# A change to a kernel

A Trainium2 kernel in raw Bass. Each change is traced through the code before it is run; then its result is given, and at the end why.

## The inputs

From the reference program:

~~~python
kernel_name = 'mk_conv_seq_d2_conv_nhwc768_r4_d220d0'
~~~

The reference program's inputs, by name, type and shape:

~~~text
x: float32 [4, 16, 16, 192]
L0_conv_ln1_g: float32 [192]
L0_conv_ln1_b: float32 [192]
L0_conv_qkv_w: float32 [192, 576]
L0_conv_qkv_b: float32 [576]
L0_conv_proj_w: float32 [192, 192]
L0_conv_proj_b: float32 [192]
L0_conv_rel_pos_h: float32 [27, 16]
L0_conv_rel_pos_w: float32 [27, 16]
L0_conv_ln2_g: float32 [192]
L0_conv_ln2_b: float32 [192]
L0_conv_fc1_w: float32 [192, 768]
L0_conv_fc1_b: float32 [768]
L0_conv_fc2_w: float32 [768, 192]
L0_conv_fc2_b: float32 [192]
L1_conv_w1: float32 [2, 8, 24, 24]
L1_conv_b1: float32 [2, 8, 24]
L1_conv_w2: float32 [2, 8, 24, 24]
L1_conv_b2: float32 [2, 8, 24]
~~~

## The kernel

This version passes the check below. Parts that the changes do not touch are left out, as marked.

~~~python
from contextlib import ExitStack
import concourse.bass as bass
from concourse import mybir
import numpy as np
F32 = mybir.dt.float32
F32R = mybir.dt.float32r
ALU = mybir.AluOpType
ACT = mybir.ActivationFunctionType
AX = mybir.AxisListType
B, H, W, C = 4, 16, 16, 192
NH, HD, WS = 12, 16, 14
MLP = 768
EPS = 1e-6
CF = C // 2
NT = B * H * W // 128
HH = NH // 2
WIN = WS * WS
HWIN = WIN // 2
GC = B * WIN
QB, QR, QN = GC, GC + 128, GC + 256
PADB = (WS - 2) * WS
PADR = WS * (WS - 2) + (WS - 2) * 2
KB, KPB = GC, GC + 112
KR = KPB + PADB
KPR = KR + 128
KN = KPR + PADR
BIG = 1e30
NB = 8
BS = C // NB
SHRINK = 0.01
NW = 9
CAS = C + 2
# ... lines 33 to 39 left out
    def key(col, kh, kw):
        for part in range(2):
            k[64 + 2 * kh + part, col] = 1
            k[96 + 2 * kw + part, col] = 1
# ... lines 44 to 116 left out
def bank_order():
    count, place = [0] * 8, {}
    def add(key, bank):
        place[key] = (bank, count[bank])
        count[bank] += 1
    turn = [0]
    def rotate(keys):
        for key in keys:
            add(key, turn[0] % 8)
            turn[0] += 1
# ... lines 127 to 138 left out
    for h in range(NH):
        for u in range(6):
            add(("S", h, u), u % 2)
            add(("E", h, u), 2 + u % 2)
        add(("pvg", h), 4 + h % 2)
        if h % 2 == 0:
            add(("pvw", h // 2), 6)
        add(("mx", h), 7)
        if h == 8:
            add("f1c", 6)
    for n in range(2):
        for u in range(2):
            add(("eT", u, n), u)
    add(("wT", 0), 0)
    turn[0] = 1
    rotate([("wT", 1), ("eT", 0, 2), ("eT", 1, 2)])
    rotate([("oT", f, bp) for bp in (2, 0, 1) for f in range(2)])
    rotate([("pr", n) for n in range(4)])
    rotate(["w2T", "b2w", "w2p"])
    rotate([("mT", 0, f) for f in range(2)])
    rotate([("f1", 0, m) for m in range(4)])
    rotate([("mT", 1, f) for f in range(2)])
    rotate([("f1", 0, m) for m in range(4, 6)] + [("f1", 1, m) for m in range(6)])
    rotate([("f2", n) for n in range(4)])
    rotate([("fa", n, f) for n in range(4) for f in range(2)])
    rotate([("fb", n) for n in range(4)])
    rotate([("fc", f, p) for f in range(2) for p in range(2)])
    rotate([("m1", f, x, p) for f in range(2) for x in range(2) for p in range(2)])
    rotate([("m2", n) for n in range(3)])
    rotate([("ia", f, n) for n in range(3) for f in range(2)])
    rotate([("ib", n) for n in range(4)])
    rotate([("ic", n) for n in range(4)])
    return place
def build(nc, a):
    place = bank_order()
    ctx = ExitStack()
    with ctx:
        def sb(name, shape, dt=F32):
            return ctx.enter_context(nc.sbuf_tensor(name, shape, dt))
        def sem(name):
            return ctx.enter_context(nc.semaphore(name))
        bank = [ctx.enter_context(nc.psum_tensor(f"bank{i}", [128, 512], F32)) for i in range(8)]
        bank_full = [sem(f"bank_full{i}") for i in range(8)]
        bank_free = [sem(f"bank_free{i}") for i in range(8)]
        def ps(key):
            return bank[place[key][0]]
        def filled(key):
            return bank_full[place[key][0]]
        def emptied(key):
            return bank_free[place[key][0]]
        def is_full(key):
            return bank_full[place[key][0]], place[key][1] + 1
        def is_read(key):
            return bank_free[place[key][0]], place[key][1] + 1
        def is_free(key):
            return bank_free[place[key][0]], place[key][1]
        ident = sb("ident", [128, 128])
# ... lines 196 to 198 left out
        ln2 = sb("ln2", [CF, 2, 2])
        bqkv = sb("bqkv", [CF, 6])
        bk4 = sb("bk4", [CF, 2])
        bv = sb("bv", [128, C])
        pb = sb("pb", [128, C])
        f2b = sb("f2b", [128, C])
        f1b = sb("f1b", [128, 6])
        f1s = sb("f1s", [128, 6])
        stats = sb("stats", [128, 2, NT, 6])
        mv = sb("mv", [128, 2, NT, 2])
        veps = sb("veps", [128, 2, NT])
        mhalf = sb("mhalf", [128, NT])
        rstd = sb("rstd", [128, 2, NT])
        wproj = sb("wproj", [CF, 2, C])
        with ExitStack() as early:
            wqkv = early.enter_context(nc.sbuf_tensor("wqkv", [CF, 2, 3 * C], F32))
            relpos = early.enter_context(nc.sbuf_tensor("relpos", [2 * WS - 1, 2, HH, HD], F32))
# ... lines 216 to 221 left out
        b2r = sb("b2r", [128, 2, C])
        NOP, NOK = 4, 5
        Q_STEPS = [(0, 0), (0, 1), (0, 2)]
        K_STEPS = [(0, 3), (0, 4), (0, 5)]
        R_STEPS = [(1, 0), (1, 1), (1, 2), (1, 3)]
        W_STEPS = [(8, 3), (9, 3), (10, 3), (11, 3)]
        W_BIAS = (NH, 2)
        AHEAD = 2
        negmax = sb("negmax", [128, 2, 10])
        negmax2 = sb("negmax2", [128, 2, 20])
        maxg = sb("maxg", [16, 2, HWIN], F32R)
        maxw = sb("maxw", [4, 2, 128], F32R)
        def raw(t):
            return t.bitcast(F32)
        ARENA = 33440
        arena = sb("arena", [128, ARENA])
        with ExitStack() as scores:
            qop = scores.enter_context(nc.sbuf_tensor("qop", [128, NOP, QN], F32R))
            kop = scores.enter_context(nc.sbuf_tensor("kop", [128, NOK, KN], F32R))
        with ExitStack() as mlp:
            h2t = mlp.enter_context(nc.sbuf_tensor("h2t", [CF, 2, 2, 1024], F32R))
# ... lines 243 to 276 left out
        wf1_raw, = layout((CF, (2, MLP), F32))
# ... lines 278 to 281 left out
        (on, onw, rden, rdenw, ot, x1, x1b, x1n, gl) = layout(
            (HWIN, (2, B, C), F32),
            (128, (2, C), F32),
            (HWIN, (2, NH, B), F32),
            (128, (NH, 2), F32),
            (CF, (2, 1024), F32),
# ... lines 288 to 304 left out
        def over(at, rows, a, b):
            return later[0:rows, at:at + a * b].rearrange("p (a b) -> p a b", a=a)
# ... lines 307 to 317 left out
        y2 = xt
        res = x1n
# ... lines 320 to 327 left out
        late_in = sem("late_in")
        wf1_in = sem("wf1_in")
# ... lines 330 to 360 left out
        y2_in = sem("y2_in")
# ... lines 362 to 366 left out
        fb_kept = sem("fb_kept")
# ... lines 368 to 370 left out
        out_stored = sem("out_stored")
# ... lines 372 to 374 left out
        GROUPS = [(0, 2 * WIN), (2 * WIN, 4 * WIN), (GC, QN)]
        def win(t, piece, b0, nb):
            if piece == "G":
                return t[:, b0 * WIN:(b0 + nb) * WIN].rearrange("p (b h w) -> p b h w", b=nb, h=WS)
            if piece == "B":
                return t[:, QB + b0 * 28:QB + (b0 + nb) * 28].rearrange("p (b h w) -> p b h w", b=nb, h=2)
            return t[:, QR + b0 * 32:QR + (b0 + nb) * 32].rearrange("p (b h w) -> p b h w", b=nb, h=H)
        def nat(t, piece, nb):
            v = t.rearrange("p (b h w) -> p b h w", b=nb, h=H)
            return {"G": v[:, :, 0:WS, 0:WS], "B": v[:, :, WS:H, 0:WS], "R": v[:, :, :, WS:W]}[piece]
# ... lines 385 to 403 left out
        def _(sp):
# ... lines 405 to 416 left out
            def second_product_over(h):
                sp.wait_ge(*is_full(("E", h, 4)))
                sp.wait_ge(*is_full(("E", h, 5)))
            def load_q(h):
                f, j = h // HH, h % HH
                if h >= NOP:
                    second_product_over(h - NOP)
                for g in range(3):
                    sp.wait_ge(*is_read(("q", f, g)))
                for part in range(2):
                    src = q2[HD * j:HD * (j + 1), f, part, None, :].to_broadcast([HD, 2, QN])
                    sp.dma_start(raw(qop[32 * part:32 * part + 32, h % NOP]), raw(src)).then_inc(q_loaded[h % NOP], 16)
            def load_k(h):
                f, j = h // HH, h % HH
                if h >= NOK:
                    second_product_over(h - NOK)
                for g in range(3):
                    sp.wait_ge(*is_read(("k", f, g)))
                sp.wait_ge(k_padded, 2 * (f + 1))
                for copy in range(2):
                    sp.dma_start(raw(kop[32 * copy:32 * copy + 32, h % NOK]),
                                 raw(k2[HD * j:HD * (j + 1), f])).then_inc(k_loaded[h % NOK], 16)
            def load_maxima(h):
                sp.wait_ge(*is_read(("mx", h)))
                sp.dma_start(raw(qop[126:128, h % NOP, 0:GC]), raw(maxg[:, h % 2])).then_inc(max_loaded[h % 2], 16)
                sp.dma_start(raw(qop[126:128, h % NOP, QB:QN]), raw(maxw[:, h % 2])).then_inc(max_loaded[h % 2], 16)
            for h in range(NH):
# ... lines 444 to 450 left out
                if h == HH + 1:
                    for i in range(NOP):
                        sp.wait_ge(r_loaded[i], 32 * len(range(i, HH, NOP)))
                    sp.dma_start(wf1_raw, a["fc1_w"].rearrange("(f p) n -> p f n", f=2)).then_inc(wf1_in, 16)
            for h in range(NH - AHEAD, NH):
                load_maxima(h)
            for n in range(4):
                sp.wait_ge(*is_read(("f2", n)))
                sp.dma_start(sd[:, 2 * n:2 * n + 2], y[:, 2 * n:2 * n + 2]).then_inc(y_stored, 16)
            sp.wait_ge(y_stored, 64)
            sw = scratch.rearrange("b h w c -> (b h) w c")
            sp.dma_start(y2[0:64, :, :], sw[:, 0:8, :]).then_inc(y2_in, 16)
            sp.dma_start(y2[64:128, 0, :], sw[:, 8, :]).then_inc(y2_in, 16)
            for j in range(1, 8):
                sp.dma_start(y2[64:128, j, :], sw[:, W - j, :]).then_inc(y2_in, 16)
            od = a["out"].rearrange("b h w c -> (b h) w c")
            for n in range(4):
                sp.wait_ge(*is_read(("ic", n)))
                sp.dma_start(od[:, 2 * n:2 * n + 2, :], res[0:64, 2 * n:2 * n + 2, :]).then_inc(out_stored, 16)
                for j in (2 * n, 2 * n + 1):
                    sp.dma_start(od[:, W - j if j else 8, :], res[64:128, j, :]).then_inc(out_stored, 16)
            sp.wait_ge(out_stored, 16 * 12)
        @block.gpsimd
        def _(pool):
            pool.dma_start(bqkv[:], a["qkv_b"].rearrange("(f p) -> p f", p=CF), allow_slow_non_contiguous=True).then_inc(bqkv_in, 16)
            pool.dma_start(bv[:], a["qkv_b"][2 * C:3 * C].partition_broadcast(128)).then_inc(bv_in, 16)
            nc.gpsimd.memset(mhalf[:], -0.5).then_inc(set_up, 1)
            nc.gpsimd.memset(h1t[:, :, QB + 112:QR], 0.0).then_inc(set_up, 1)
            for f in range(2):
                nc.gpsimd.memset(raw(relc[:, f, :, :, QB + 112:QR]), 0.0).then_inc(set_up, 1)
            nc.gpsimd.memset(negmax[:], 0.0).then_inc(set_up, 1)
            pool.wait_ge(set_up, 5)
            for i in range(2):
# ... lines 484 to 486 left out
            def halves(row):
                return row.rearrange("n o -> (n o)").rearrange("(f p) -> p f", p=CF)
# ... lines 489 to 555 left out
        def normalised(eng, key, f, bp, into):
            eng.wait_ge(*is_full(key))
            for piece in "GBR":
                ins = into(win(h1t[:, f], piece, 2 * bp, 2), nat(ps(key)[0:CF, :], piece, 2))
            ins.then_inc(emptied(key), 1)
        def outputs_read(eng, copy, f, bp):
            key = ("oT", f, bp)
            eng.wait_ge(*is_full(key))
            if bp < 2:
                ins = copy(nat(ot[:, f, 512 * bp:512 * bp + 512], "G", 2),
                           ps(key)[0:CF, 0:2 * WIN].rearrange("p (b h w) -> p b h w", b=2, h=WS))
            else:
                copy(nat(ot[:, f], "B", B), ps(key)[0:CF, 0:112].rearrange("p (b h w) -> p b h w", b=B, h=2))
                ins = copy(nat(ot[:, f], "R", B),
                           ps(key)[0:CF, 128:256].rearrange("p (b h w) -> p b h w", b=B, h=H))
            ins.then_inc(emptied(key), 1)
        def fa_read(eng, copy, n, f):
            key = ("fa", n, f)
            eng.wait_ge(*is_full(key))
            src = ps(key)[0:CF, 0:400].rearrange("p (t m) -> p t m", t=2)
            dst = ya[:, f].rearrange("p (m g) -> p m g", m=16)[:, :, 16 * n:16 * n + 16]
            copy(dst.rearrange("p m (t h) -> p t m h", t=2),
                 src[:, :, 0:128].rearrange("p t (m h) -> p t m h", m=16))
            dst = an[:, f].rearrange("p (v g) -> p v g", v=NW)[:, :, 16 * n:16 * n + 16]
            copy(dst.rearrange("p v (t h) -> p t v h", t=2),
                 src[:, :, 128:200].rearrange("p t (v h) -> p t v h", v=NW)).then_inc(emptied(key), 1)
        def ia_read(eng, copy, n, f):
            key = ("ia", f, n)
            eng.wait_ge(*is_full(key))
            dst = iv[:, f].rearrange("p (m g) -> p m g", m=16)
            if n < 2:
                copy(dst[:, :, 28 * n:28 * n + 28].rearrange("p m (t g) -> p t m g", t=2),
                     ps(key)[0:CF, 0:448].rearrange("p (t m g) -> p t m g", t=2, m=16)).then_inc(emptied(key), 1)
            else:
                copy(dst[:, :, 56:64],
                     ps(key)[0:CF, 0:128].rearrange("p (m g) -> p m g", m=16)).then_inc(emptied(key), 1)
        def pair(key):
            return ps(key)[:, 0:2 * CAS].rearrange("p (j c) -> p j c", j=2)
        def k_places(key, f, g, part):
            c0, c1 = GROUPS[g]
            src = ps(key)[0:CF, 0:c1 - c0]
            if g < 2:
                return k2[:, f, part, c0:c1], src
            dst = k2[:, f, part, KB:KB + 2 * (KR - KB)].rearrange("p (g c) -> p g c", g=2)[:, :, 0:128]
            return dst, src.rearrange("p (g c) -> p g c", g=2)
        @block.scalar
        def _(act):
# ... lines 603 to 618 left out
            def rel_high(f, axis, p):
                key = ("rel", f, axis, p)
                act.wait_ge(*is_full(key))
                for src, dst in rel_pieces(axis, ps(key)[0:84, :], p, relc[:, f, axis, 0]):
                    ins = nc.scalar.copy(dst, src)
                ins.then_inc(r_high, 1)
# ... lines 625 to 639 left out
            def k_high_part(f, g):
                key = ("k", f, g)
                act.wait_ge(*is_full(key))
                dst, src = k_places(key, f, g, 0)
                nc.scalar.activation(dst, src, ACT.Identity, bias=bk4[:, f:f + 1]).then_inc(k_high, 1)
# ... lines 645 to 687 left out
                            nc.scalar.activation(dst[0:r1, m % 2, 128:384], src[0:r1, 128:384],
                                                 ACT.Exp).then_inc(emptied(key), 1)
                    if u == 1 and 0 <= m - 1 < NH:
                        key = ("pvg", m - 1)
                        act.wait_ge(*is_full(key))
                        nc.scalar.copy(ev[:, m - 1], ps(key)[:, 0:WIN]).then_inc(emptied(key), 1)
            for bp in (2, 0, 1):
                outputs_read(act, nc.scalar.copy, 0, bp)
            act.wait_ge(*is_full("w2T"))
            nc.scalar.copy(w2t.rearrange("p x f c -> p (x f c)"), ps("w2T")[0:CF, 0:4 * CF]).then_inc(emptied("w2T"), 1)
            act.wait_ge(late_in, 15 * 16)
            def h2_high_part(bp):
                for f in range(2):
                    key = ("mT", bp, f)
                    act.wait_ge(*is_full(key))
                    nc.scalar.copy(h2t[:, 0, f, 512 * bp:512 * bp + 512], ps(key)[0:CF, :]).then_inc(h2_high, 1)
            h2_high_part(0)
            act.wait_ge(*is_read("f1c"))
            for n in range(2):
                for m in range(6):
                    if (n, m) == (0, 4):
                        h2_high_part(1)
                    key = ("f1", n, m)
                    act.wait_ge(*is_full(key))
                    nc.scalar.activation(gl[:, m, 512 * n:512 * n + 512], ps(key)[:, :], ACT.Gelu,
                                         bias=f1s[:, m:m + 1]).then_inc(emptied(key), 1)
            for n in range(4):
                fa_read(act, nc.scalar.copy, n, 0)
            for n in range(4):
                key = ("fb", n)
                act.wait_ge(*is_full(key))
                nc.scalar.copy(fbp[:, 2 * n:2 * n + 2], pair(key)[:, :, 0:C]).then_inc(fb_kept, 1)
            for f in range(2):
                for x in range(2):
                    for p in range(2):
                        key = ("m1", f, x, p)
                        act.wait_ge(*is_full(key))
                        c0, c1 = ((0, 252), (252, 576))[p]
                        nc.scalar.activation(o1[:, x, f, c0:c1], ps(key)[0:CF, 0:c1 - c0], ACT.Relu,
                                             bias=b1c[:, x, f:f + 1]).then_inc(emptied(key), 1)
            for n in range(3):
# ... lines 729 to 734 left out
        def _(dve):
            def norm_stats(ln, i, src):
                for t in range(4 * i, 4 * i + 4):
                    ins = nc.vector.bn_stats(stats[:, ln, t], src[:, t])
                ins.then_inc(stats_done, 1)
                dve.wait_ge(stats_done, 2 * ln + i + 1)
                for t in range(4 * i, 4 * i + 4):
                    ins = nc.vector.bn_aggr(mv[:, ln, t], stats[:, ln, t])
                ins.then_inc(mean_done, 1)
                dve.wait_ge(mean_done, 2 * ln + i + 1)
                nc.vector.tensor_scalar(veps[:, ln, 4 * i:4 * i + 4], mv[:, ln, 4 * i:4 * i + 4, 1], EPS, None,
                                        ALU.add).then_inc(veps_done, 1)
# ... lines 747 to 777 left out
            def rel_low(f, axis, p):
                key = ("rel", f, axis, p)
                dve.wait_ge(r_high, 4 * f + 2 * axis + p + 1)
                part = ps(key)[0:84, :]
                for (src, low), (_, high) in zip(rel_pieces(axis, part, p, relc[:, f, axis, 1]),
                                                 rel_pieces(axis, part, p, relc[:, f, axis, 0])):
                    ins = nc.vector.tensor_tensor(low, src, high.bitcast(F32), ALU.subtract)
                ins.then_inc(emptied(key), 1)
            def q_low(f, g):
                key, (c0, c1) = ("q", f, g), GROUPS[g]
                dve.wait_ge(q_high, 3 * f + g + 1)
                nc.vector.scalar_tensor_tensor(q2[:, f, 1, c0:c1], ps(key)[0:CF, 0:c1 - c0], bqkv[:, f:f + 1],
                                               q2[:, f, 0, c0:c1].bitcast(F32), ALU.add,
                                               ALU.subtract).then_inc(emptied(key), 1)
            def k_low(f, g):
                key = ("k", f, g)
                dve.wait_ge(k_high, 3 * f + g + 1)
                dst, src = k_places(key, f, g, 1)
                high, _ = k_places(key, f, g, 0)
                nc.vector.scalar_tensor_tensor(dst, src, bk4[:, f:f + 1], high.bitcast(F32), ALU.add,
                                               ALU.subtract).then_inc(emptied(key), 1)
# ... lines 799 to 807 left out
            def values(n):
                key = ("v", n)
                dve.wait_ge(*is_full(key))
                rows, tiles = (HWIN, 2) if n < 4 else ((112, 1), (128, 1))[n - 4]
                t = 2 * n if n < 4 else 4 + n
                nc.vector.tensor_tensor(
                    vaug[0:rows, t:t + tiles, :, 0:HD],
                    ps(key)[0:rows, 0:tiles * C].rearrange("p (t h d) -> p t h d", t=tiles, h=NH),
                    bv[0:rows, None].to_broadcast([rows, tiles, C]).rearrange("p t (h d) -> p t h d", h=NH),
                    ALU.add).then_inc(emptied(key), 1)
            recips = [0]
            def over_sums(key, src, rd, dst):
                dve.wait_ge(*is_full(key))
                nc.vector.reciprocal(rd, src[:, :, :, HD]).then_inc(rden_done, 1)
                recips[0] += 1
                dve.wait_ge(rden_done, recips[0])
                nc.vector.tensor_tensor(dst, src[:, :, :, 0:HD], rd[:, :, :, None].to_broadcast(list(dst.shape)),
                                        ALU.mult).then_inc(emptied(key), 1)
            def tokens_g(u, n):
                key = ("eT", u, n)
                over_sums(key, ps(key)[0:HWIN, :].rearrange("p (h b d) -> p h b d", h=4, b=B),
                          rden[:, u, 4 * n:4 * n + 4],
                          on[:, u].rearrange("p b (h d) -> p h b d", h=NH)[:, 4 * n:4 * n + 4])
            def tokens_w(n):
                key, hs = ("wT", n), (8, 4)[n]
                over_sums(key, ps(key)[:, 0:64 * hs].rearrange("p (h g d) -> p h g d", h=hs, g=2),
                          rdenw[:, 8 * n:8 * n + hs],
                          onw.rearrange("p g (h d) -> p h g d", h=NH)[:, 8 * n:8 * n + hs])
# ... lines 836 to 838 left out
            for n in range(NH + 3):
                for u in range(6):
# ... lines 841 to 856 left out
                    if (n, u) in W_STEPS:
                        c, x = divmod(W_STEPS.index((n, u)), 2)
                        dve.wait_ge(wf1_high, W_STEPS.index((n, u)) + 1)
                        cols = slice(MLP // 2 * x, MLP // 2 * (x + 1))
                        nc.vector.scalar_tensor_tensor(wf1[:, 1, c, cols], wf1_raw[:, c, cols], ln2[:, c, 0:1],
                                                       wf1[:, 0, c, cols].bitcast(F32), ALU.mult,
                                                       ALU.subtract).then_inc(wf1_split, 1)
                    if (n, u) == W_BIAS:
                        dve.wait_ge(*is_full("f1c"))
                        nc.vector.tensor_tensor(f1s[:], ps("f1c")[:, 0:6], f1b[:], ALU.add).then_inc(emptied("f1c"), 1)
                    if u == 1 and 4 <= n <= NH + 2 and n % 2 == 0:
                        i = (n - 4) // 2
                        key = ("pvw", i)
                        dve.wait_ge(*is_full(key))
# ... lines 871 to 893 left out
            def residual(n):
                key = ("pr", n)
                dve.wait_ge(*is_full(key))
                nc.vector.tensor_tensor(x1[:, 2 * n:2 * n + 2], ps(key)[:, 0:2 * C].rearrange("p (t c) -> p t c", t=2),
                                        xt[:, 2 * n:2 * n + 2], ALU.add).then_inc(emptied(key), 1)
            def x1_normalised(i):
                dve.wait_ge(rstd_done, 3 + i)
                for t in range(4 * i, 4 * i + 4):
                    ins = nc.vector.tensor_scalar(x1n[:, t], x1[:, t], mv[:, 1, t, 0:1], rstd[:, 1, t:t + 1],
                                                  ALU.subtract, ALU.mult)
                ins.then_inc(x1n_done, 1)
            def h2_low_part(bp):
                for f in range(2):
                    key = ("mT", bp, f)
                    dve.wait_ge(h2_high, 2 * bp + f + 1)
                    nc.vector.tensor_tensor(h2t[:, 1, f, 512 * bp:512 * bp + 512], ps(key)[0:CF, :],
                                            h2t[:, 0, f, 512 * bp:512 * bp + 512].bitcast(F32),
                                            ALU.subtract).then_inc(emptied(key), 1)
            residual(0)
            residual(1)
            dve.wait_ge(*is_read(("pr", 0)))
            dve.wait_ge(*is_read(("pr", 1)))
            norm_stats(1, 0, x1)
            residual(2)
            x1_normalised(0)
            residual(3)
            dve.wait_ge(late_in, 15 * 16)
            h2_low_part(0)
            dve.wait_ge(*is_read(("pr", 2)))
            dve.wait_ge(*is_read(("pr", 3)))
            norm_stats(1, 1, x1)
            x1_normalised(1)
            dve.wait_ge(*is_full("w2p"))
            dve.wait_ge(wps_done, 1)
            nc.vector.tensor_tensor(wab[:, 0], ps("w2p")[0:CF, 0:2 * CF].rearrange("p (f c) -> p f c", f=2),
                                    wbd[:, 1, 0], ALU.add)
            nc.vector.tensor_tensor(wab[:, 1], ps("w2p")[0:CF, 2 * CF:4 * CF].rearrange("p (f c) -> p f c", f=2),
                                    wps[:], ALU.add).then_inc(emptied("w2p"), 1)
            dve.wait_ge(*is_full("b2w"))
            dve.wait_ge(bsum_done, 1)
            nc.vector.tensor_tensor(bs, ps("b2w")[:, 0:C], bsum, ALU.add).then_inc(emptied("b2w"), 1)
            h2_low_part(1)
            dve.wait_ge(x1b_done, NT)
            for n in range(4):
                key = ("f2", n)
                dve.wait_ge(*is_full(key))
                nc.vector.tensor_tensor(y[:, 2 * n:2 * n + 2], ps(key)[:, 0:2 * C].rearrange("p (t c) -> p t c", t=2),
                                        x1b[:, 2 * n:2 * n + 2], ALU.add).then_inc(emptied(key), 1)
            for n in range(4):
                fa_read(dve, nc.vector.tensor_copy, n, 1)
            for n in range(4):
                key = ("fb", n)
                dve.wait_ge(fb_kept, n + 1)
                nc.vector.tensor_copy(fbf[:, 2 * n:2 * n + 2], pair(key)[:, :, C:0:-1]).then_inc(emptied(key), 1)
            for f in range(2):
                for p, (c0, c1) in enumerate(((0, 512), (512, 576))):
                    key = ("fc", f, p)
                    dve.wait_ge(*is_full(key))
                    nc.vector.tensor_copy(dk[:, f, c0:c1], ps(key)[0:CF, 0:c1 - c0]).then_inc(emptied(key), 1)
            for n in range(3):
# ... lines 954 to 960 left out
                nc.vector.tensor_scalar(sc[0:rows, t], sm[0:rows, t], -SHRINK, SHRINK, ALU.max,
                                        ALU.min).then_inc(clipped, 1)
                dve.wait_ge(clipped, n + 1)
                nc.vector.tensor_tensor(ss[0:rows, t], sm[0:rows, t], sc[0:rows, t], ALU.subtract).then_inc(shrunk, 1)
            for n in range(3):
                ia_read(dve, nc.vector.tensor_copy, n, 1)
            for n in (1, 3):
                key = ("ib", n)
                dve.wait_ge(*is_full(key))
                nc.vector.tensor_copy(ibq[:, 2 * n:2 * n + 2], pair(key)).then_inc(emptied(key), 1)
            dve.wait_ge(y2_in, 9 * 16)
            for n in range(4):
                key = ("ic", n)
                dve.wait_ge(*is_full(key))
                nc.vector.scalar_tensor_tensor(res[:, 2 * n:2 * n + 2],
                                               ps(key)[:, 0:2 * C].rearrange("p (t c) -> p t c", t=2),
                                               1.0 / (B * H * W * C), y2[:, 2 * n:2 * n + 2], ALU.mult,
                                               ALU.add).then_inc(emptied(key), 1)
        @block.tensor
        def _(pe):
            mm = nc.tensor.matmul
            pe.wait_ge(small_in, 48)
            for bp in range(2):
                pe.wait_ge(xn_done, bp + 1)
                for f in range(2):
                    key = ("hT", bp, f)
                    for t in range(4):
                        ins = nc.tensor.transpose(ps(key)[0:CF, 128 * t:128 * t + 128],
                                                  xn[:, 4 * bp + t, CF * f:CF * f + CF], ident[:])
                    ins.then_inc(filled(key), 1)
            pe.wait_ge(rel_in, 48)
            for ax in range(2):
# ... lines 993 to 997 left out
            def rel(f, axis, p):
                pe.wait_ge(q_high, 3 * (f + 1))
                pe.wait_ge(*is_read(("relp", axis)))
                qb = qf[:, f].rearrange("p (b h w) -> p b h w", b=B, h=H)
                key = ("rel", f, axis, p)
                pe.wait_ge(*is_free(key))
                for i in range(8):
                    r = 8 * p + i
                    rhs = qb[:, :, r, :] if axis == 0 else qb[:, :, :, r]
                    ins = mm(ps(key)[0:84, 64 * i:64 * i + 64], relw[:, axis, r % WS], rhs, start=True, stop=True)
                ins.then_inc(filled(key), 1)
            def values(n):
                key = ("v", n)
                pe.wait_ge(*is_free(key))
                spans = [(HWIN * (2 * n + t), HWIN) for t in range(2)] if n < 4 else [((QB, 112), (QR, 128))[n - 4]]
                for t, (c0, rows) in enumerate(spans):
                    for c in range(2):
                        ins = mm(ps(key)[0:rows, C * t:C * t + C], h1t[:, c, c0:c0 + rows], wqkv[:, c, 2 * C:3 * C],
                                 start=c == 0, stop=c == 1)
                ins.then_inc(filled(key), 1)
            def product(name, f, g):
                key, (c0, c1), x = (name, f, g), GROUPS[g], "qk".index(name)
                pe.wait_ge(*is_free(key))
                if name == "k":
                    pe.wait_ge(k_scaled, 3)
                for c in range(2):
                    pe.wait_ge(*is_read(("hT", min(g, 1), c)))
                for c in range(2):
                    ins = mm(ps(key)[0:CF, 0:c1 - c0], wqkv[:, c, C * x + CF * f:C * x + CF * f + CF],
                             h1t[:, c, c0:c1], start=c == 0, stop=c == 1)
                ins.then_inc(filled(key), 1)
            for name in "qk":
                for g in range(3):
                    product(name, 0, g)
            for n in range(4):
                rel(0, *divmod(n, 2))
            for n in range(6):
                values(n)
            def bias_through_fc1():
                pe.wait_ge(wf1_in, 16)
                pe.wait_ge(late_in, 15 * 16)
                pe.wait_ge(*is_free("f1c"))
                for m in range(6):
                    for c in range(2):
                        ins = mm(ps("f1c")[:, m:m + 1], wf1_raw[:, c, 128 * m:128 * m + 128], ln2[:, c, 1:2],
                                 start=c == 0, stop=c == 1)
                ins.then_inc(filled("f1c"), 1)
            def maxima(h):
                o = h % NOP
                for u in range(6):
                    key = ("S", h, u)
                    if u == 0:
                        pe.wait_ge(q_loaded[o], 32 * (h // NOP + 1))
                        pe.wait_ge(r_loaded[o], 32 * (h // NOP + 1))
                        pe.wait_ge(k_loaded[h % NOK], 32 * (h // NOK + 1))
                    pe.wait_ge(*is_free(key))
                    if u < 4:
                        for t in range(2):
                            c0 = WIN * u + HWIN * t
                            ins = mm(ps(key)[0:HWIN, WIN * t:WIN * t + WIN], qop[0:126, o, c0:c0 + HWIN],
                                     kop[0:126, h % NOK, WIN * u:WIN * u + WIN], start=True, stop=True)
                    else:
                        q0, k0, k1 = ((QB, KB, KR), (QR, KR, KN))[u - 4]
                        ins = mm(ps(key)[:, 0:k1 - k0], qop[0:126, o, q0:q0 + 128], kop[0:126, h % NOK, k0:k1],
                                 start=True, stop=True)
                    ins.then_inc(filled(key), 1)
                    yield
            def shifted(h):
# ... lines 1066 to 1112 left out
            def max_rows(h):
                key = ("mx", h)
                pe.wait_ge(*is_free(key))
                pe.wait_ge(max_split, h + 1)
                nc.tensor.transpose(ps(key)[0:16, 0:HWIN], negmax2[0:HWIN, h % 2, 0:16], ident[0:HWIN, 0:HWIN])
                nc.tensor.transpose(ps(key)[0:4, 128:256], negmax2[:, h % 2, 16:20], ident[:]).then_inc(filled(key), 1)
            def tokens_g(u, n):
                key = ("eT", u, n)
                pe.wait_ge(*is_free(key))
                pe.wait_ge(*is_read(("pvg", 4 * n + 3)))
                for i in range(4):
                    ins = nc.tensor.transpose(ps(key)[0:HWIN, 128 * i:128 * i + 128],
                                              ev[:, 4 * n + i, HWIN * u:HWIN * u + HWIN], ident[:])
                ins.then_inc(filled(key), 1)
            def tokens_w(n):
                key, pairs = ("wT", n), (range(0, 4), range(4, 6))[n]
                pe.wait_ge(*is_free(key))
                pe.wait_ge(*is_read(("pvw", pairs[-1])))
                for i, p in enumerate(pairs):
                    ins = nc.tensor.transpose(ps(key)[:, 128 * i:128 * i + 128], evw[:, p], ident[:])
                ins.then_inc(filled(key), 1)
            pe.wait_ge(v_padded, 1)
            pe.wait_ge(rows_set, 2)
            pe.wait_ge(rows_copied, 16 * (NOP + NOK - 2))
            for n in range(NH + 3):
# ... lines 1138 to 1140 left out
                for u in range(6):
                    if first:
                        next(first)
                    if (n, u) in Q_STEPS:
                        product("q", 1, Q_STEPS.index((n, u)))
                    if (n, u) in K_STEPS:
                        product("k", 1, K_STEPS.index((n, u)))
                    if (n, u) in R_STEPS:
                        rel(1, *divmod(R_STEPS.index((n, u)), 2))
                    if (n, u) == W_BIAS:
                        bias_through_fc1()
                    if u == 1 and 1 <= n <= NH:
                        max_rows(n - 1)
                    if second:
                        next(second)
                    if u == 0 and second and m >= 1:
                        values_g(m - 1, 1)
# ... lines 1158 to 1215 left out
            def normalised_t(bp):
                pe.wait_ge(x1n_done, bp + 1)
                for f in range(2):
                    key = ("mT", bp, f)
                    pe.wait_ge(*is_free(key))
                    for t in range(4):
                        ins = nc.tensor.transpose(ps(key)[0:CF, 128 * t:128 * t + 128],
                                                  x1n[:, 4 * bp + t, CF * f:CF * f + CF], ident[:])
                    ins.then_inc(filled(key), 1)
            def hidden(n, ms):
                for m in ms:
                    key = ("f1", n, m)
                    pe.wait_ge(*is_free(key))
                    for i, (x, w, c) in enumerate(((0, 0, 0), (0, 1, 0), (0, 0, 1), (0, 1, 1), (1, 0, 0), (1, 0, 1))):
                        if x == 0:
                            pe.wait_ge(h2_high, 2 * n + c + 1)
                        else:
                            pe.wait_ge(*is_read(("mT", n, c)))
                        ins = mm(ps(key)[:, :], wf1[:, w, c, 128 * m:128 * m + 128],
                                 h2t[:, x, c, 512 * n:512 * n + 512], start=i == 0, stop=i == 5)
                    ins.then_inc(filled(key), 1)
            pe.wait_ge(wf1_split, len(W_STEPS))
            normalised_t(0)
            hidden(0, range(0, 4))
            normalised_t(1)
            hidden(0, range(4, 6))
            hidden(1, range(0, 6))
            for n in range(4):
                key = ("f2", n)
                pe.wait_ge(*is_free(key))
                for m in range(6):
                    pe.wait_ge(*is_read(("f1", n // 2, m)))
                for t in range(2):
                    for m in range(6):
                        ins = mm(ps(key)[:, C * t:C * t + C], gl[:, m, 128 * (2 * n + t):128 * (2 * n + t) + 128],
                                 wf2[:, m], start=m == 0, stop=m == 5)
                ins.then_inc(filled(key), 1)
            pe.wait_ge(tables_in, 6 * 16)
            for n in range(4):
                pe.wait_ge(*is_read(("f2", n)))
                for f in range(2):
                    key = ("fa", n, f)
                    pe.wait_ge(*is_free(key))
                    for t in range(2):
                        ins = mm(ps(key)[0:CF, 200 * t:200 * t + 200], y[:, 2 * n + t, CF * f:CF * f + CF], fw,
                                 start=True, stop=True)
                    ins.then_inc(filled(key), 1)
            for n in range(4):
                for f in range(2):
                    pe.wait_ge(*is_read(("fa", n, f)))
            for n in range(4):
                key = ("fb", n)
                pe.wait_ge(*is_free(key))
                for t in range(2):
                    for f in range(2):
                        j = 2 * n + t
                        ins = mm(ps(key)[:, CAS * t:CAS * t + CAS], ya[:, f, 128 * j:128 * j + 128], cas[:, f],
                                 start=f == 0, stop=f == 1)
                ins.then_inc(filled(key), 1)
            for f in range(2):
                for p, js in enumerate((range(0, 7), range(7, 8))):
                    key = ("fc", f, p)
                    pe.wait_ge(*is_free(key))
                    for j in js:
                        pe.wait_ge(*is_read(("fb", j // 2)))
                        n, c0 = (128, 0) if j == 0 else (64, (64 * (j + 1)) % 512)
                        at = 0 if j == 0 else 256
                        mm(ps(key)[0:CF, c0:c0 + n], fbp[:, j, CF * f:CF * f + CF], fg[:, at:at + n],
                           start=True, stop=False)
                        ins = mm(ps(key)[0:CF, c0:c0 + n], fbf[:, j, CF * f:CF * f + CF], fg[:, at + n:at + 2 * n],
                                 start=False, stop=True)
                    ins.then_inc(filled(key), 1)
            for f in range(2):
                for p in range(2):
                    pe.wait_ge(*is_read(("fc", f, p)))
                for x in range(2):
                    for p in range(2):
                        key = ("m1", f, x, p)
                        pe.wait_ge(*is_free(key))
                        k, nk = (t[:, f].rearrange("p (v g) -> p v g", v=NW) for t in (dk, an))
                        def tiles(t):
                            return t[:, :, 28 * p:28 * p + 28].rearrange("p v (t g) -> p t v g", t=2)
                        for i, (w, v) in enumerate(((0, (k, nk)[x]), (1, (nk, k)[x]))):
                            ins = mm(ps(key)[0:CF, 0:252], wbd[:, 0, w, f], tiles(v), start=i == 0, stop=i == 1)
                        if p == 1:
                            for i, (w, v) in enumerate(((0, (k, nk)[x]), (1, (nk, k)[x]))):
                                ins = mm(ps(key)[0:CF, 252:324], wbd[:, 0, w, f], v[:, :, 56:64],
                                         start=i == 0, stop=i == 1)
                        ins.then_inc(filled(key), 1)
            for f in range(2):
                for x in range(2):
                    for p in range(2):
                        pe.wait_ge(*is_read(("m1", f, x, p)))
            pe.wait_ge(*is_read("w2p"))
            for n in range(3):
                key = ("m2", n)
                pe.wait_ge(*is_free(key))
                for t in range(2 if n < 2 else 1):
                    g0, g1 = 14 * (2 * n + t), min(14 * (2 * n + t) + 14, 64)
                    rows = NW * (g1 - g0)
                    for f in range(2):
                        for x in range(2):
                            lhs = o1[:, x, f, NW * g0:NW * g1]
                            ins = mm(ps(key)[0:rows, C * t + CF * f:C * t + CF * f + CF], lhs, wab[:, x, f],
                                     start=x == 0, stop=x == 1)
                ins.then_inc(filled(key), 1)
            for n in range(3):
                pe.wait_ge(shrunk, n + 1)
                for f in range(2):
                    key = ("ia", f, n)
                    pe.wait_ge(*is_free(key))
                    for t in range(2 if n < 2 else 1):
                        rows, tab = (126, iw14) if n < 2 else (72, iw8)
# ... lines 1329 to 1355 left out
_INS = {"x": "x", "L0_conv_ln1_g": "ln1_g", "L0_conv_ln1_b": "ln1_b", "L0_conv_qkv_w": "qkv_w",
# ... lines 1357 to 1360 left out
def kernel(**inputs):
# ... lines 1362 to 1366 left out
    for name, v in {**given, **tables()}.items():
        arrays[f"in_{name}"] = v
        aps[name] = nc.dram_tensor(f"in_{name}", v.shape, mybir.dt.from_np(v.dtype), kind="ExternalInput").ap()
    aps["scratch"] = nc.dram_tensor("scratch", (B, H, W, C), F32, kind="Internal").ap()
    aps["out"] = nc.dram_tensor("out_dram", (B, H, W, C), F32, kind="ExternalOutput").ap()
# ... lines 1372 to 1375 left out
~~~

## The check

Each version is built for the chip and then run in the instruction-level simulator with its race detector on. The run must end, and the outputs must be finite and agree with the reference within bounds. A version can fail by a data race, a semaphore race, a deadlock, NaN or inf, wrong values, a read of memory that it has not written, or a refusal by the build. The simulator fills memory that was never written with NaN and refuses most reads of bytes that still belong to an earlier tile.

## Change 1, to the kernel above

~~~diff
--- before.py
+++ after.py
@@ -144,7 +144,7 @@
         if h % 2 == 0:
             add(("pvw", h // 2), 6)
         add(("mx", h), 7)
-        if h == 8:
+        if h == 6:
             add("f1c", 6)
     for n in range(2):
         for u in range(2):
@@ -163,7 +163,7 @@
     rotate([("fa", n, f) for n in range(4) for f in range(2)])
     rotate([("fb", n) for n in range(4)])
     rotate([("fc", f, p) for f in range(2) for p in range(2)])
-    rotate([("m1", f, x, p) for f in range(2) for x in range(2) for p in range(2)])
+    rotate([("m1", f, x, p) for p in range(2) for f in range(2) for x in range(2)])
     rotate([("m2", n) for n in range(3)])
     rotate([("ia", f, n) for n in range(3) for f in range(2)])
     rotate([("ib", n) for n in range(4)])
@@ -203,6 +203,7 @@
         pb = sb("pb", [128, C])
         f2b = sb("f2b", [128, C])
         f1b = sb("f1b", [128, 6])
+        gelu_warm = sb("gelu_warm", [128, 1])
         f1s = sb("f1s", [128, 6])
         stats = sb("stats", [128, 2, NT, 6])
         mv = sb("mv", [128, 2, NT, 2])
@@ -225,7 +226,7 @@
         K_STEPS = [(0, 3), (0, 4), (0, 5)]
         R_STEPS = [(1, 0), (1, 1), (1, 2), (1, 3)]
         W_STEPS = [(8, 3), (9, 3), (10, 3), (11, 3)]
-        W_BIAS = (NH, 2)
+        B_STEPS = [(10, 2), (10, 4), (10, 5), (11, 2), (11, 4), (11, 5)]
         AHEAD = 2
         negmax = sb("negmax", [128, 2, 10])
         negmax2 = sb("negmax2", [128, 2, 20])
@@ -691,6 +692,7 @@
                         key = ("pvg", m - 1)
                         act.wait_ge(*is_full(key))
                         nc.scalar.copy(ev[:, m - 1], ps(key)[:, 0:WIN]).then_inc(emptied(key), 1)
+            nc.scalar.activation(gelu_warm[:], negmax[:, 0, 0:1], ACT.Gelu)
             for bp in (2, 0, 1):
                 outputs_read(act, nc.scalar.copy, 0, bp)
             act.wait_ge(*is_full("w2T"))
@@ -717,9 +719,9 @@
                 key = ("fb", n)
                 act.wait_ge(*is_full(key))
                 nc.scalar.copy(fbp[:, 2 * n:2 * n + 2], pair(key)[:, :, 0:C]).then_inc(fb_kept, 1)
-            for f in range(2):
-                for x in range(2):
-                    for p in range(2):
+            for p in range(2):
+                for f in range(2):
+                    for x in range(2):
                         key = ("m1", f, x, p)
                         act.wait_ge(*is_full(key))
                         c0, c1 = ((0, 252), (252, 576))[p]
@@ -861,7 +863,7 @@
                         nc.vector.scalar_tensor_tensor(wf1[:, 1, c, cols], wf1_raw[:, c, cols], ln2[:, c, 0:1],
                                                        wf1[:, 0, c, cols].bitcast(F32), ALU.mult,
                                                        ALU.subtract).then_inc(wf1_split, 1)
-                    if (n, u) == W_BIAS:
+                    if (n, u) == (NH, 0):
                         dve.wait_ge(*is_full("f1c"))
                         nc.vector.tensor_tensor(f1s[:], ps("f1c")[:, 0:6], f1b[:], ALU.add).then_inc(emptied("f1c"), 1)
                     if u == 1 and 4 <= n <= NH + 2 and n % 2 == 0:
@@ -919,10 +921,6 @@
             residual(3)
             dve.wait_ge(late_in, 15 * 16)
             h2_low_part(0)
-            dve.wait_ge(*is_read(("pr", 2)))
-            dve.wait_ge(*is_read(("pr", 3)))
-            norm_stats(1, 1, x1)
-            x1_normalised(1)
             dve.wait_ge(*is_full("w2p"))
             dve.wait_ge(wps_done, 1)
             nc.vector.tensor_tensor(wab[:, 0], ps("w2p")[0:CF, 0:2 * CF].rearrange("p (f c) -> p f c", f=2),
@@ -932,6 +930,10 @@
             dve.wait_ge(*is_full("b2w"))
             dve.wait_ge(bsum_done, 1)
             nc.vector.tensor_tensor(bs, ps("b2w")[:, 0:C], bsum, ALU.add).then_inc(emptied("b2w"), 1)
+            dve.wait_ge(*is_read(("pr", 2)))
+            dve.wait_ge(*is_read(("pr", 3)))
+            norm_stats(1, 1, x1)
+            x1_normalised(1)
             h2_low_part(1)
             dve.wait_ge(x1b_done, NT)
             for n in range(4):
@@ -943,7 +945,7 @@
                 fa_read(dve, nc.vector.tensor_copy, n, 1)
             for n in range(4):
                 key = ("fb", n)
-                dve.wait_ge(fb_kept, n + 1)
+                dve.wait_ge(*is_full(key))
                 nc.vector.tensor_copy(fbf[:, 2 * n:2 * n + 2], pair(key)[:, :, C:0:-1]).then_inc(emptied(key), 1)
             for f in range(2):
                 for p, (c0, c1) in enumerate(((0, 512), (512, 576))):
@@ -1033,15 +1035,16 @@
                 rel(0, *divmod(n, 2))
             for n in range(6):
                 values(n)
-            def bias_through_fc1():
-                pe.wait_ge(wf1_in, 16)
-                pe.wait_ge(late_in, 15 * 16)
-                pe.wait_ge(*is_free("f1c"))
-                for m in range(6):
-                    for c in range(2):
-                        ins = mm(ps("f1c")[:, m:m + 1], wf1_raw[:, c, 128 * m:128 * m + 128], ln2[:, c, 1:2],
-                                 start=c == 0, stop=c == 1)
-                ins.then_inc(filled("f1c"), 1)
+            def bias_through_fc1(m):
+                if m == 0:
+                    pe.wait_ge(wf1_in, 16)
+                    pe.wait_ge(late_in, 15 * 16)
+                    pe.wait_ge(*is_free("f1c"))
+                for c in range(2):
+                    ins = mm(ps("f1c")[:, m:m + 1], wf1_raw[:, c, 128 * m:128 * m + 128], ln2[:, c, 1:2],
+                             start=c == 0, stop=c == 1)
+                if m == 5:
+                    ins.then_inc(filled("f1c"), 1)
             def maxima(h):
                 o = h % NOP
                 for u in range(6):
@@ -1147,8 +1150,8 @@
                         product("k", 1, K_STEPS.index((n, u)))
                     if (n, u) in R_STEPS:
                         rel(1, *divmod(R_STEPS.index((n, u)), 2))
-                    if (n, u) == W_BIAS:
-                        bias_through_fc1()
+                    if (n, u) in B_STEPS:
+                        bias_through_fc1(B_STEPS.index((n, u)))
                     if u == 1 and 1 <= n <= NH:
                         max_rows(n - 1)
                     if second:
@@ -1277,6 +1280,7 @@
                     key = ("fc", f, p)
                     pe.wait_ge(*is_free(key))
                     for j in js:
+                        pe.wait_ge(fb_kept, j // 2 + 1)
                         pe.wait_ge(*is_read(("fb", j // 2)))
                         n, c0 = (128, 0) if j == 0 else (64, (64 * (j + 1)) % 512)
                         at = 0 if j == 0 else 256
@@ -1285,11 +1289,11 @@
                         ins = mm(ps(key)[0:CF, c0:c0 + n], fbf[:, j, CF * f:CF * f + CF], fg[:, at + n:at + 2 * n],
                                  start=False, stop=True)
                     ins.then_inc(filled(key), 1)
-            for f in range(2):
-                for p in range(2):
-                    pe.wait_ge(*is_read(("fc", f, p)))
-                for x in range(2):
-                    for p in range(2):
+            for p in range(2):
+                for f in range(2):
+                    for i in range(2):
+                        pe.wait_ge(*is_read(("fc", f, i)))
+                    for x in range(2):
                         key = ("m1", f, x, p)
                         pe.wait_ge(*is_free(key))
                         k, nk = (t[:, f].rearrange("p (v g) -> p v g", v=NW) for t in (dk, an))
@@ -1302,14 +1306,13 @@
                                 ins = mm(ps(key)[0:CF, 252:324], wbd[:, 0, w, f], v[:, :, 56:64],
                                          start=i == 0, stop=i == 1)
                         ins.then_inc(filled(key), 1)
-            for f in range(2):
-                for x in range(2):
-                    for p in range(2):
-                        pe.wait_ge(*is_read(("m1", f, x, p)))
             pe.wait_ge(*is_read("w2p"))
             for n in range(3):
                 key = ("m2", n)
                 pe.wait_ge(*is_free(key))
+                for f in range(2):
+                    for x in range(2):
+                        pe.wait_ge(*is_read(("m1", f, x, min(n, 1))))
                 for t in range(2 if n < 2 else 1):
                     g0, g1 = 14 * (2 * n + t), min(14 * (2 * n + t) + 14, 64)
                     rows = NW * (g1 - g0)
~~~

### Trace

1. The hunks in order:
   - `bank_order`: `f1c` is placed in bank 6 at `h == 6` instead of 8.
   - `bank_order`: the `m1` keys rotate p, f, x instead of f, x, p.
   - New `gelu_warm` [128, 1] in SBUF.
   - `W_BIAS` gives way to six `B_STEPS`.
   - ACT gains a Gelu that reads `negmax[:, 0, 0:1]`.
   - ACT reads `m1` in p, f, x order.
   - DVE reads `f1c` at (12, 0) instead of (12, 2).
   - DVE runs `norm_stats(1, 1, x1)` and `x1_normalised(1)` after the `w2p` and `b2w` reads.
   - DVE's `fb` copy waits `is_full(key)` instead of `fb_kept`.
   - PE: `bias_through_fc1(m)` is spread over the steps.
   - PE: `fc` adds a `fb_kept` wait.
   - PE: the `m1` loops are reordered; the block of `m1` waits before `m2` moves inside its loop.

2. `f1c` in bank 6. The attention entries of that bank are now pvw 0, 1, 2, 3, f1c, pvw 4, 5. DVE reads pvw i at n = 2i+4, u = 1: pvw 3 at (10, 1), pvw 4 at (12, 1). PE starts the bias at (10, 2) after `is_free("f1c")`, which needs the pvw 3 read. Is pvw 3 issued by PE before (10, 2)? `values_w` call lines are left out. The old code had f1c after pvw 4 and waited for it at (12, 2), the same distance from the reading step. The last column is issued at (11, 5), DVE reads at (12, 0), and pvw 4 follows at (12, 1). Read order on DVE equals placement order, so no cycle shows.

3. The bias inputs. At m = 0 PE waits `wf1_in` 16 and `late_in` 240; the increment comes at m = 5 only. Each column is its own closed group (`start=c == 0, stop=c == 1`), and no pvw 4 write can enter bank 6 until f1c is read. Does waiting on `late_in` at n = 10 instead of 12 risk a cycle? The issuing lines are left out. `W_STEPS` at (8, 3) already read `ln2[:, c, 0:1]`, which is at least a sign that late inputs arrive by then. `wf1_raw` was issued at h = 7. `f1b` stays behind the same PE waits.

4. `gelu_warm`. It is 4 bytes per partition itself; the sum cannot be formed from the printed lines, and the growth is tiny. Its source `negmax` was cleared whole by `nc.gpsimd.memset(negmax[:], 0.0)`, so it is written on all 128 partitions. The last writer of half 0 is DVE for head 10. PE's `max_rows(10)` waits `max_split`, its result goes through `load_maxima` to the second product, and ACT has waited for the resulting E and pvg banks before the Gelu. The destination is never read. Operands are SBUF fp32 with matching shape, legal on ScalarE.

5. DVE reorder. DVE now waits w2p, `wps_done`, b2w and `bsum_done` before producing veps for ln 1, i = 1. PE's side: placement gives w2T 6, b2w 7, w2p 0, mT(0) 1 and 2, f1(0, 0..3) 3 to 6, mT(1) 7 and 0. DVE has passed `h2_low_part(0)`, which needs mT(0), placed after w2p. mT(1) in banks 7 and 0 needs the b2w and w2p reads, and these come before `x1_normalised(1)`. What if the producer of `wps_done` first waits for the second `veps_done`? Those producer lines are left out, so nothing printed closes or opens that cycle.

6. `m1` and `m2` placement. After the reset to turn 1, the turns reach: fa 37..44, fb 45..48 in banks 5, 6, 7, 0; fc 49..52 in 1, 2, 3, 4; m1 53..60 in 5, 6, 7, 0, 1, 2, 3, 4; m2 in 5, 6, 7. PE, ACT and `bank_order` all walk p, f, x. PE waits both fc halves of f before each m1 pair, so `dk` is complete.

7. `m2` data. Trip n = 0 reads o1 columns 0..252, which are p = 0 (`(0, 252)`). Trip n = 1 reads 252..504 and n = 2 reads 504..576, both p = 1. `min(n, 1)` chooses exactly those, over both f and x. The removed block is covered.

8. `fb`, lifetime first. DVE alone increments `emptied(key)`, so bank_free no longer shows that ACT has finished. The next writers of banks 5, 6, 7, 0 are m1 with p = 0. Before them PE runs `fc`, where fc(0, 0) covers j = 0..6 and so waits `fb_kept` 4 at j = 6. Hence ACT's four copies are done before any rewrite, and `fbp` is written before PE uses it. The write-after-read suspicion is answered by the added PE wait.

9. `fb`, simultaneous access. ACT: `act.wait_ge(*is_full(key))`, then a copy of `pair(key)[:, :, 0:C]`. DVE: `dve.wait_ge(*is_full(key))`, then a copy of `pair(key)[:, :, C:0:-1]`. Trip n = 0: both wait on bank_full[5] at the same value and read all 128 partitions of bank 5, columns within 0..388. Is either delayed past the other by anything? PE issued fb only after `is_read(("fa", n, f))` for every n and f, so ACT has finished the f = 0 copies and DVE the f = 1 copies. Both are parked on the same semaphore, and the one increment releases them together. Middle trip n = 2 in bank 7 and last trip n = 3 in bank 0 have the same form. The removed `fb_kept` wait was the only order between the two readers.

10. Is a pair of reads harmless? The Trainium skill's PSUM page says two engines may not access one bank and quadrant together; ScalarE read with VectorE read raises `PSUM_COLLISION` and the readers mostly get wrong data. All four quadrants are shared here. The printed passing code orders its other two-reader banks: `rel_low` after `r_high`, `q_low` after `q_high`, `k_low` after `k_high`, `h2_low_part` after `h2_high`. The fb pair is now the exception.

11. Weighing. The m1/m2 reorder, the f1c move and the Gelu warm-up close on printed lines as far as those go. The pool order behind `wps_done` stays unseen. The first fault met on the printed lines is the unordered ACT and DVE access to bank 5 at fb n = 0, present on every schedule since one increment wakes both. The expected failure is a PSUM bank conflict, reported as a race. The remaining doubt is whether the detector counts two reads.

Verdict before the run: it fails with a data race (chance of passing: 38 in 100).

### Result

The version failed with a data race.

~~~text
PsumBankConflict: PSUM bank conflict (core 0): Activation READ(bank5) and the earlier DVE READ(bank5) both use PSUM bank 5, partitions 0-31, and nothing orders them: the earlier instruction is DVE instruction #278 and engine Activation is only synchronized with DVE instructions through #277.
Prior Instruction I-1473 : DVE TensorCopy wait:S[bank_full5]>=18 out=[dt.float32@later_set+4736:[[11080, 128], [1, 384]]] in=[dt.float32@bank5_set+192:[[512, 128], [194, 2], [-1, 192]]]  update:S[bank_free5]++1
Current Instruction I-924 : ACT TensorCopy wait:S[bank_full5]>=18 out=[dt.float32@later_set+3200:[[11080, 128], [1, 384]]] in=[dt.float32@bank5_set:[[512, 128], [194, 2], [1, 192]]]  update:S[fb_kept]++1
~~~

## Trying a fix

Step 9 found this fault: `bank_full5` at 18 releases both fb n = 0 readers, and DVE instruction #278 is unordered with the ACT copy, which is synchronized with DVE only through #277. The changed DVE wait set it off; ordering DVE behind `fb_kept` cures all four trips.

~~~diff
--- before.py
+++ after.py
@@ -946,5 +946,5 @@
             for n in range(4):
                 key = ("fb", n)
-                dve.wait_ge(*is_full(key))
+                dve.wait_ge(fb_kept, n + 1)
                 nc.vector.tensor_copy(fbf[:, 2 * n:2 * n + 2], pair(key)[:, :, C:0:-1]).then_inc(emptied(key), 1)
             for f in range(2):
~~~

ACT raises `fb_kept` when its copy of trip n completes, and DVE reads the same bank only after n + 1, so the two reads never meet. ACT does not wait for DVE in this loop, so no cycle arises. The added PE wait on `fb_kept` becomes redundant but harmless. The remaining risk lies behind fb, in the reordered `m1` and `m2` code; its banks, order of reads and column ranges agree in the trace. Chance of passing: 90 in 100.

The patched version passed the check.

The run confirms that making DVE wait for ACT's copy cures the fault in the simulator (the patched version was not run on a chip). The patch gives up the change's intended overlap of the two `fb` reads. It leaves `pe.wait_ge(fb_kept, j // 2 + 1)` in place, now redundant, since the DVE read that `is_read(("fb", j // 2))` counts already follows `fb_kept`. The other hunks passed together; none was tested alone.

## Why change 1 failed

The deciding rule is in the Trainium skill's PSUM page: two engines on one bank and quadrant collide, ScalarE read with VectorE read included. Before the change, `dve.wait_ge(fb_kept, n + 1)` kept each DVE read behind ACT's. The wait moved to PE protects `fbp` and the reuse of the banks, but cannot separate the reads. By that page a chip is harmed when the reads overlap: an error status, and mostly wrong data for the readers.

The trace in hindsight. Step 9 decided it by comparing the two waits and finding one shared increment; step 10 supplied the collision rule for two reads. Step 5 left the producer behind `wps_done` open, and steps 2 to 4 leaned on the left-out `values_w` calls, the `late_in` issue and the writers of `negmax`. The first result settles the doubt whether two reads count as a conflict. The patched version keeps the bias steps, the warm-up Gelu and the DVE reorder and passes, so the check found no deadlock or race in them, though the left-out lines remain unread.

To carry over. When a wait between two engines that access the same PSUM bank and quadrant is moved or replaced, check that their accesses are still ordered with each other. Accesses by two different engines among TensorE, ScalarE and VectorE collide there if they overlap, two reads included, even when the data lifetime is safe.
